# A change to a kernel

A Trainium2 kernel in raw Bass. Each change is traced through the code before it is run; then its result is given, and at the end why.

## The inputs

The reference program's inputs, by name, type and shape:

~~~text
x: float32 [8, 1024, 128]
adj: float32 [8, 1024, 1024]
L0_gnn_W_t: float32 [128, 128]
L0_gnn_b_t: float32 [128]
L0_gnn_W_h: float32 [128, 128]
L0_gnn_theta: float32 [128, 128]
L0_ffn_Wr: float32 [128, 8]
L0_ffn_W1s: float32 [128, 512]
L0_ffn_b1s: float32 [512]
L0_ffn_W2s: float32 [512, 128]
L0_ffn_b2s: float32 [128]
L0_ffn_W1p: float32 [8, 128, 512]
L0_ffn_b1p: float32 [8, 512]
L0_ffn_W2p: float32 [8, 512, 128]
L0_ffn_b2p: float32 [8, 128]
L1_gnn_W_lin: float32 [128, 128]
L1_gnn_b_lin: float32 [128]
L1_gnn_W_q: float32 [128, 128]
L1_gnn_W_k: float32 [128, 128]
L1_gnn_ln_g: float32 [128]
L1_gnn_ln_b: float32 [128]
L1_ffn_W_fx: float32 [512, 128]
L1_ffn_b_fx: float32 [512]
L1_ffn_W_x: float32 [512, 128]
L1_ffn_b_x: float32 [512]
L1_ffn_W_slice: float32 [64, 64]
L1_ffn_b_slice: float32 [64]
L1_ffn_temperature: float32 [1, 8, 1, 1]
L1_ffn_hy_in_w: float32 [1168, 512]
L1_ffn_hy_conv_w: float32 [640, 3]
L1_ffn_hy_conv_b: float32 [640]
L1_ffn_hy_dt_bias: float32 [8]
L1_ffn_hy_A_log: float32 [8]
L1_ffn_hy_D: float32 [8]
L1_ffn_hy_fcD_w: float32 [8, 512]
L1_ffn_hy_norm_w: float32 [512]
L1_ffn_hy_out_w: float32 [512, 512]
L1_ffn_out_w: float32 [128, 512]
L1_ffn_out_b: float32 [128]
~~~

## The kernel

This version passes the check below. Parts that the changes do not touch are left out, as marked.

~~~python
import concourse.bass as bass
from concourse import mybir
from contextlib import ExitStack
fp32 = mybir.dt.float32
fp32r = mybir.dt.float32r
ALU = mybir.AluOpType
ACT = mybir.ActivationFunctionType
AX = mybir.AxisListType
P = 128
B, N, D = 8, 1024, 128
T = N // P
HALF = 512
# ... lines 13 to 892 left out
def is_graph(i):
    return 0 <= i < B
# ... lines 895 to 904 left out
def attention_gnn_stage(nc, x_in, ys, slots, kept, X, W, x_out, adjT, b_lin, ln_g, ln_b, ident, gathered,
                        done_sems):
    with ExitStack() as ctx:
# ... lines 908 to 937 left out
        dg_psum, ds_ready, deg_ready, raw_ready = sem("dg_psum"), sem("ds_ready"), sem("deg_ready"), sem("raw_ready")
        qk_ready, xs_ready = sem("qk_ready"), sem("xs_ready")
        y_psum, yT_ready, yg_ready = sem("y_psum"), sem("yT_ready"), sem("yg_ready")
        shifted, out_ready = sem("shifted"), sem("out_ready")
        dve_step = sem("dve_step")
        block = ctx.enter_context(nc.Block())
        full = side_counts()
        by_head = lambda a: a.rearrange("p t (h c) -> p t h c", h=HEADS)
        quarter = lambda a: a.rearrange("p (t n) -> p t n", n=P)
        flat = lambda a: a.rearrange("p t d -> p (t d)")
        row = lambda b: b.rearrange("(a n) -> a n", a=1).to_broadcast([P, D])
        cols = lambda half: slice(half * HALF, (half + 1) * HALF)
        tiles = lambda half: slice(half * 4, half * 4 + 4)
        def wait_multiplied(eng, g):
            eng.wait_ge(ah_dve, g + 1)
        @block.sync
        def _(sp):
            def load_adj(g):
                if g >= B * STEPS:
                    return
                i, n = divmod(g, STEPS)
                half, t = divmod(n, T)
                if g >= ADJ_BUFS:
                    wait_multiplied(sp, g - ADJ_BUFS)
                sp.dma_start(A[g % ADJ_BUFS][:, :], adjT[i, t * P:(t + 1) * P, cols(half)]).then_inc(adj_loaded[g % ADJ_BUFS], 16)
            def load_x(i):
                sp.wait_ge(side_full, full["xn1", i - 1])
                sp.dma_start(X[:, :, :], tiled(x_in[i])).then_inc(x_loaded, 16)
            def keep_x(i):
                sp.wait_ge(x_ready, i)
                sp.dma_start(tiled(kept[i]), X[:, :, :]).then_inc(x_kept, 16)
            for g in range(2):
                load_adj(g)
            load_x(1)
            for dst, src in ((bias, b_lin), (gain, ln_g), (shift, ln_b)):
                sp.dma_start(dst[:, :], row(src)).then_inc(w_loaded, 16)
            for i in range(B + 2):
                for n in range(STEPS):
                    load_adj(STEPS * i + n + 2)
                    if n == stats_step(i) and is_graph(i + 1):
                        keep_x(i + 1)
                    if n == 2 and is_graph(i - 2):
                        wait(sp, out_ready, i - 2)
                        sp.dma_start(R[:, :, :], tiled(kept[i - 2])).then_inc(r_loaded, 16)
                    if n == 11 and is_graph(i + 2):
                        load_x(i + 2)
                    if n == 15 and is_graph(i - 2):
                        sp.wait_ge(out_ready, i - 1)
                        sp.dma_start(tiled(x_out[i - 2]), Y[:, :, :]).then_inc(stored, 16)
            sp.wait_ge(stored, 16 * B)
        @block.gpsimd
        def _(pool):
            limit = pool.to_reg(ROUTED * G - 1)
            pool.memset(power[:, :], -0.5).then_inc(consts, 1)
            pool.memset(ones[:, :], 1.0).then_inc(consts, 1)
            pool.wait_ge(consts, 1)
            wide = lambda a: a[:, :].unsqueeze(1).to_broadcast([P, T, D])
            def root(i, half):
                pool.wait_ge(deg_ready, 2 * i + half + 1)
                pool.tensor_tensor(raw[:, tiles(half), :], deg[:, tiles(half), :], power[:, :].rearrange(
                    "p (t h) -> p t h", h=HEADS)[:, tiles(half), :], ALU.pow).then_inc(raw_ready, 1)
            def gather(i, part):
                if is_graph(i):
                    wait(pool, x_ready, i - 1)
                    for m in part:
                        k, t = divmod(m, T)
                        pool.indirect_dma_start(
                            Gt[k][:, t, :], None, ys,
                            bass.IndirectOffsetOnAxis(ap=slots[:, k, T * i + t:T * i + t + 1], axis=0),
                            bounds_check=limit).then_inc(gathered, 16)
            def combine(i):
                pool.wait_ge(gathered, 256 * i + 256)
                pool.tensor_tensor(Gt[0][:, :, :], Gt[0][:, :, :], Gt[1][:, :, :], ALU.add).then_inc(pair_ready, 1)
                pool.wait_ge(pair_ready, i)
                pool.wait_ge(x_loaded, 16 * i)
                pool.tensor_tensor(X[:, :, :], X[:, :, :], Gt[0][:, :, :], ALU.add).then_inc(x_ready, 1)
            gather(1, range(16))
            combine(1)
            norm_in.power(pool, power, 0, 0)
            gather(2, range(10))
# ... lines 1018 to 1028 stand in the diff
                gather(i + 2, range(4))
                if is_graph(i + 1):
                    norm_in.power(pool, power, i, i % 2)
                if is_graph(i - 1):
                    root(i - 1, 1)
                gather(i + 2, range(4, 8))
                if is_graph(i - 2):
                    pool.wait_ge(w_loaded, 48)
                    pool.wait_ge(r_loaded, 16 * (i - 1))
                    pool.tensor_tensor(R[:, :, :], R[:, :, :], wide(shift), ALU.add).then_inc(shifted, 1)
                    norm_y.power(pool, power, i - 2, i % 2)
                gather(i + 2, range(8, 16))
                if is_graph(i):
                    root(i, 0)
                if is_graph(i + 2):
                    combine(i + 2)
            for done in done_sems:
                pool.sem_clear(done)
        @block.tensor
        def _(pe):
            pe.wait_ge(consts, 2)
            def scores(i, n):
                g = STEPS * i + n
                half, t = divmod(n, T)
                if n == 0:
                    pe.wait_ge(qk_ready, 4 * i + 2)
                if n == T // 2:
                    pe.wait_ge(qk_ready, 4 * i + 3)
                if n == T:
                    pe.wait_ge(qk_ready, 4 * i + 4)
                wait(pe, att_ready, g)
                for h in range(HEADS):
                    rows = slice(h * HD, (h + 1) * HD)
                    mm = pe.matmul(S[:, h, :], K[rows, t * P:(t + 1) * P], Q[rows, cols(half)], start=True, stop=True)
                mm.then_inc(s_psum, 1)
            def products(i, n):
                half, t = divmod(n, T)
                if n == 0:
                    pe.wait_ge(xs_ready, 2 * i + 1)
                if n == T // 2:
                    pe.wait_ge(xs_ready, 2 * i + 2)
                if t == 0 and i > 0:
                    pe.wait_ge(yT_ready, NH * (i - 1) + half + 1)
                ah = AH[(STEPS * i + n) % UNITS]
                for h in range(HEADS):
                    mm = pe.matmul(YA[h * HD:(h + 1) * HD, half, :], XT[:, t, h * HD:(h + 1) * HD], ah[:, h, :],
                                   start=(t == 0), stop=(t == T - 1))
                mm.then_inc(y_psum, 1)
            def degrees(i, n):
                g = STEPS * i + n
                half, t = divmod(n, T)
                if t == 0:
                    wait(pe, ds_ready, NH * i + half)
                wait_multiplied(pe, g)
                ah = AH[g % UNITS]
                for h in range(HEADS):
                    mm = pe.matmul(DG[h * HD:(h + 1) * HD, :], ones[:, :], ah[:, h, :], start=(t == 0), stop=(t == T - 1))
                if t == T - 1:
                    mm.then_inc(dg_psum, 1)
            def side(what, i):
                count = full[what, i]
                wait(pe, side_free, count - 1)
                half = int(what[-1])
                if what[:-1] == "deg":
                    pe.wait_ge(ds_ready, NH * i + half + 1)
                    for c in range(4):
                        mm = pe.transpose(M[:, c * P:(c + 1) * P], DS[:, c * P:(c + 1) * P], ident[:, :])
                elif what[:-1] == "y":
                    pe.wait_ge(yT_ready, NH * i + half + 1)
                    for c in range(4):
                        mm = pe.transpose(M[:, c * P:(c + 1) * P], YT[:, (4 * half + c) * P:(4 * half + c + 1) * P], ident[:, :])
                elif what[:-1] == "xn":
                    wait(pe, xn_ready, i)
                    for c in range(4):
                        mm = pe.transpose(M[:, c * P:(c + 1) * P], X[:, 4 * half + c, :], ident[:, :])
                elif what[:-1] == "x":
                    for c in range(4):
                        mm = pe.matmul(M[:, c * P:(c + 1) * P], xnT[:, (4 * half + c) * P:(4 * half + c + 1) * P], W[:, 2, :],
                                       start=True, stop=True)
                else:
# ... lines 1109 to 1176 left out
        def _(dve):
# ... lines 1178 to 1183 left out
                dve.tensor_tensor(ah[:, :, :], ah[:, :, :], A[g % ADJ_BUFS][:, :].unsqueeze(1).to_broadcast([P, HEADS, HALF]),
                                  ALU.mult).then_inc(ah_dve, 1)
            def stats_x(i):
                dve.wait_ge(x_ready, i)
                norm_in.stats(dve, X, i - 1, (i - 1) % 2)
            def apply_x(i):
                dve.wait_ge(x_kept, 16 * i)
                norm_in.apply(dve, X, X, i - 1, (i - 1) % 2).then_inc(xn_ready, 1)
            def read_degrees(i, half):
                dve.wait_ge(side_full, full[f"deg{half}", i])
                found = M[:, :].rearrange("p (c h k) -> p c h k", c=4, h=HEADS)[:, :, :, 0]
                wait(dve, raw_ready, 2 * i + half - 1)
                dve.tensor_scalar(deg[:, tiles(half), :], found, 1.1754944e-38, None, ALU.max).then_inc(deg_ready, 1)
                dve.tensor_scalar(mask[:, tiles(half), :], found, 0.0, None, ALU.is_gt).then_inc(side_free, 1)
            def scale_X(i, half):
                dve.wait_ge(raw_ready, 2 * i + half + 1)
                dve.wait_ge(side_free, full[f"deg{half}", i])
                d = dis[i % 2]
                chain.link(dve.tensor_tensor(d[:, tiles(half), :], raw[:, tiles(half), :], mask[:, tiles(half), :], ALU.mult))
                if i > 0:
                    dve.wait_ge(y_psum, STEPS * (i - 1) + T + 4 * half + 4)
                dve.tensor_tensor(by_head(XT[:, tiles(half), :]), by_head(XR[:, tiles(half), :]),
                                  d[:, tiles(half), :].unsqueeze(3).to_broadcast([P, 4, HEADS, HD]),
                                  ALU.mult).then_inc(xs_ready, 1)
            def scale_Y(i, half):
                dve.wait_ge(side_full, full[f"y{half}", i])
                if half == 0:
                    wait(dve, stored, 16 * i)
                dve.tensor_tensor(by_head(Y[:, tiles(half), :]), by_head(quarter(M[:, :])),
                                  dis[i % 2][:, tiles(half), :].unsqueeze(3).to_broadcast([P, 4, HEADS, HD]),
                                  ALU.mult).then_inc(side_free, 1)
            def stats_y(i):
                dve.wait_ge(side_free, full["y1", i])
                norm_y.stats(dve, Y, i, i % 2)
            def gain_Y(i):
                for t in range(T):
                    ins = dve.scalar_tensor_tensor(out=Y[:, t, :], in0=Y[:, t, :], scalar=norm_y.mean[i % 2][:, t:t + 1],
                                                   in1=gain[:, :], op0=ALU.subtract, op1=ALU.mult)
                ins.then_inc(yg_ready, 1)
            def finish(i):
                dve.wait_ge(yg_ready, i + 1)
                dve.wait_ge(shifted, i + 1)
                dve.wait_ge(norm_y.rstd_ready, i + 1)
                for t in range(T):
                    ins = dve.scalar_tensor_tensor(out=Y[:, t, :], in0=Y[:, t, :], scalar=norm_y.rstd[i % 2][:, t:t + 1],
                                                   in1=R[:, t, :], op0=ALU.mult, op1=ALU.add)
                ins.then_inc(out_ready, 1)
            def leak(a):
                return dve.scalar_tensor_tensor(out=a, in0=a, scalar=0.01, in1=a, op0=ALU.mult, op1=ALU.max)
            def leak_qk(dst, i, name):
                dve.wait_ge(side_free, full[name, i])
                leak(dst[:, cols(int(name[-1]))]).then_inc(qk_ready, 1)
            def make_X(i, half):
                if i == 0:
                    dve.wait_ge(w_loaded, 48)
                dve.wait_ge(side_full, full[f"x{half}", i])
                wait(dve, xs_ready, 2 * i)
                dve.tensor_tensor(XR[:, tiles(half), :], quarter(M[:, :]), bias[:, :].unsqueeze(1).to_broadcast([P, 4, D]),
                                  ALU.add).then_inc(side_free, 1)
                dve.wait_ge(side_free, full[f"x{half}", i])
                chain.step(leak(flat(XR[:, tiles(half), :])))
            leak_qk(Q, 0, "q0")
            leak_qk(K, 0, "k0")
            for i in range(B + 2):
                for n in range(STEPS):
                    if n == 2 and is_graph(i - 1):
                        read_degrees(i - 1, 1)
                    if n == 3 and is_graph(i - 2):
                        scale_Y(i - 2, 0)
                    if n == 5 and is_graph(i - 2):
                        scale_Y(i - 2, 1)
                    if n in (6, 7) and is_graph(i):
                        make_X(i, n - 6)
                    if n == 10 and is_graph(i):
                        read_degrees(i, 0)
                    if is_graph(i):
                        multiply(STEPS * i + n)
                    if n == stats_step(i) and is_graph(i + 1):
                        stats_x(i + 1)
                    if n == 1 and is_graph(i):
# ... lines 1264 to 1270 stand in the diff
                    if n == 5 and is_graph(i - 2):
                        stats_y(i - 2)
                    if n == 8 and is_graph(i - 2):
                        gain_Y(i - 2)
                    if n == 9 and is_graph(i - 2):
                        finish(i - 2)
                    if n == 12 and is_graph(i + 1):
                        leak_qk(Q, i + 1, "q0")
                    if n == 14 and is_graph(i + 1):
                        leak_qk(K, i + 1, "k0")
                    if n == 15 and is_graph(i):
                        scale_X(i, 0)
SH, SP_, G_N = 8, 64, 64
INNER = SH * SP_
KT = INNER // P
NS = 64
CONV_K = 3
IN_PROJ = 2 * INNER + 2 * NS + 2 * SH
LAG = 4
SW_BUFS = 6
def slicing_stage(nc, x_in, W_x, b_xT, W_sliceT, b_slice, temperature, W_fxT, b_fx, ident, SWT, ST, scratch):
    with ExitStack() as ctx:
        sb = lambda name, shape, dt=fp32: ctx.enter_context(nc.sbuf_tensor("s_" + name, shape, dt))
        ps = lambda name, shape: ctx.enter_context(nc.psum_tensor("s_" + name, shape, fp32))
        sem = lambda name: ctx.enter_context(nc.semaphore("s_" + name))
        wx = scratch[0:SP_, 0:SH * P].rearrange("c (h d) -> c h d", h=SH)
        bx = scratch[0:SP_, SH * P:2 * SH * P].rearrange("c (h d) -> c h d", h=SH)
        bxc, wsl = sb("bxc", [SP_, SH]), sb("wsl", [SP_, G_N])
        bsl, temp = sb("bsl", [P, G_N]), sb("temp", [P, SH])
        Wc, bias = sb("Wc", [P, INNER]), sb("bias", [P, INNER])
        wfx, bfx = sb("wfx", [P, INNER]), sb("bfx", [1, INNER])
        power = sb("power", [P, T])
        X = ST[:, 0:KT // 2, :, :].rearrange("p k b g -> p (k b g)").rearrange("p (t d) -> p t d", t=T)
        xn = [sb(f"xn{u}", [P, T, D + 1]) for u in range(2)]
        xnT = [sb(f"xnT{u}", [P, N]) for u in range(2)]
        SW = [sb(f"SW{k}", [P, SH, G_N]) for k in range(SW_BUFS)]
        top = [sb(f"top{u}", [P, SH]) for u in range(2)]
        total, inv = sb("total", [P, SH]), [sb(f"inv{u}", [P, SH]) for u in range(2)]
        sn = sb("sn", [P, KT])
        xs = ST[:, KT // 2:KT, :, :].rearrange("p k b g -> p (k b g)")[:, 0:KT * (D + 1)].rearrange("p (k d) -> p k d", k=KT)
        snT = sb("snT", [1, KT, B, P])
        XST = scratch[:, 0:KT * B * P].rearrange("p (k b j) -> p k b j", k=KT, b=B)
        shift = [sb(f"shift{u}", [P, T]) for u in range(2)]
        TP = ps("TP", [P, T, P])
        LG = [ps(f"LG{u}", [P, INNER]) for u in range(2)]
        XS = ps("XS", [P, KT, 256])
        SP_T = [ps(f"SPT{u}", [P, KT, P]) for u in range(2)]
        shift_ready = sem("shift_ready")
        w_loaded, consts, x_loaded = sem("w_loaded"), sem("consts"), sem("x_loaded")
        norm_in = LayerNorm(sb, sem)
        xn_ready, xnT_psum, xnT_ready = sem("xn_ready"), sem("xnT_psum"), sem("xnT_ready")
        lg_psum, lg_read, centred = sem("lg_psum"), sem("lg_read"), sem("centred")
        top_ready, exp_ready, inv_ready, sw_ready = sem("top_ready"), sem("exp_ready"), sem("inv_ready"), sem("sw_ready")
        sw_used, swT_ready = sem("sw_used"), sem("swT_ready")
        xs_ready, xsT_psum, xsT_ready, st_psum, st_ready = (
            sem("xs_ready"), sem("xsT_psum"), sem("xsT_ready"), sem("st_psum"), sem("st_ready"))
        dve_step = sem("dve_step")
        block = ctx.enter_context(nc.Block())
        LOADS = 7
        SETUP_STEPS = 4
        def over_graphs(body):
            for i in range(B):
                body(i, i % 2, i == 0, i == B - 1)
        @block.sync
        def _(sp):
            row = lambda b, parts: b.rearrange("(a n) -> a n", a=1).to_broadcast([parts, b.shape[0]])
            sp.dma_start(wx, W_x.rearrange("(h c) d -> c h d", c=SP_)).then_inc(w_loaded, 16)
            sp.dma_start(bxc[:, :], b_xT).then_inc(w_loaded, 16)
            sp.dma_start(wsl[:, :], W_sliceT).then_inc(w_loaded, 16)
            sp.dma_start(bsl[:, :], row(b_slice, P)).then_inc(w_loaded, 16)
            sp.dma_start(temp[:, :], row(temperature.rearrange("a h b c -> (a h b c)"), P)).then_inc(w_loaded, 16)
            sp.dma_start(wfx[:, :], W_fxT).then_inc(w_loaded, 16)
            sp.dma_start(bfx[:, :], row(b_fx, 1)).then_inc(w_loaded, 16)
            def load_x(i):
                wait(sp, xn_ready, T * i)
                sp.dma_start(X[:, :, :], tiled(x_in[i])).then_inc(x_loaded, 16)
            for i in range(B):
                load_x(i)
        @block.gpsimd
        def _(pool):
# ... lines 1351 to 2023 left out
~~~

## The check

Each version is built for the chip and then run in the instruction-level simulator with its race detector on. The run must end, and the outputs must be finite and agree with the reference within bounds. A version can fail by a data race, a semaphore race, a deadlock, NaN or inf, wrong values, a read of memory that it has not written, or a refusal by the build. The simulator fills memory that was never written with NaN and refuses most reads of bytes that still belong to an earlier tile.

## Change 1, to the kernel above

~~~diff
--- before.py
+++ after.py
@@ -1018,11 +1018,9 @@
             root(0, 0)
             gather(2, range(10, 16))
             combine(2)
-            gather(3, range(2))
             root(0, 1)
-            gather(3, range(2, 8))
             norm_in.power(pool, power, 1, 1)
-            gather(3, range(8, 16))
+            gather(3, range(16))
             root(1, 0)
             combine(3)
             for i in range(2, B + 2):
@@ -1264,7 +1262,7 @@
                         leak_qk(K, i, "k1")
                     if n == 2 and is_graph(i):
                         leak_qk(Q, i, "q1")
-                    if n == 4 and is_graph(i - 1):
+                    if n == (5 if i == 1 else 4) and is_graph(i - 1):
                         scale_X(i - 1, 1)
                     if n == max(4, stats_step(i) + 2) and is_graph(i + 1):
                         apply_x(i + 1)
~~~

### Trace

1. Hunk 1, Pool queue before the loop: `gather(3, range(2))` and `gather(3, range(2, 8))` go, and `gather(3, range(8, 16))` becomes `gather(3, range(16))` after `norm_in.power(pool, power, 1, 1)`. It touches `Gt[0]`, `Gt[1]`, `slots`, `gathered`, and a wait on `x_ready`. Hunk 2, DVE queue: for i == 1 only, `scale_X(0, 1)` moves from n=4 to n=5. It touches `dis[0]`, `raw`, `mask`, `XR`, `XT`, `raw_ready`, `xs_ready` and the chain.

2. Are all pieces of graph 3 still gathered once? Before: 0-1, 2-7, 8-15, sixteen DMAs. After: m=0..15, with k=0,1 and t=0..7. Each adds 16, so 256. `combine(3)` waits `gathered` for 256*3+256 = 1024, four graphs of 256 counting graph 0. The total is unchanged.

3. May a gather overwrite `Gt` while `combine(2)` reads it? `wait(pool, x_ready, i - 1)` gives x_ready >= 2, reached by the second add of `combine(2)`, which reads `Gt[0]`. The first add reads `Gt[1]` and is covered by `pair_ready` >= 2 before it. The wait travels with the gather call. Graph 2's DMAs were complete at `gathered` >= 768, so no two graphs mix on that semaphore.

4. What did the removed gathers' x_ready wait protect on Pool? `root(0, 1)` now directly follows the X add of `combine(2)`. It reads `deg` half 1 and `power`, and writes `raw` half 1; X and Gt are untouched. The Trainium skill's GPSIMD page warns that consecutive Pool instructions are no barrier between the cores, but no bytes are shared here. `deg` is covered by `deg_ready` >= 2; `power` by `consts` >= 1 together with the earlier unchanged uses. `norm_in.power(…, 1, 1)` uses statistics that `stats_x(2)` makes after `dve.wait_ge(x_ready, 2)`; its body is left out, but its order after `root(0, 1)` is unchanged.

5. Can delaying the gathers form a cycle? The Pool order of compute remains combine(2), root(0,1), power(1,1), root(1,0), combine(3). The sixteen gathers now stand behind power(1,1), as the last eight already did. `gathered` is waited on only in `combine` in the printed lines, and the one for graph 3 already stood behind power(1,1). So no printed waiter gains a dependency.

6. Hunk 2, DVE trip i=1. n=2: `read_degrees(0, 1)` increments deg_ready to 2. n=4: multiply(20). n=5: multiply(21), then `scale_X(0, 1)`. It waits raw_ready >= 2, from root(0,1), whose own wait is deg_ready 2. Could `apply_x(2)` now precede it? If `stats_step(1)` <= 2, apply_x(2) is at n=4. It then needs power(1,1), which stands behind root(0,1), not behind scale_X. That closes.

7. Is `XR` overwritten too early? `make_X(1, 0)` is at n=6, and waits `xs_ready` >= 2. `scale_X(0, 0)` at i=0, n=15 gives 1; scale_X(0,1) at n=5 gives 2, ahead of n=6 in the same queue. One more step later would have blocked; n=5 does not.

8. Other buffers of scale_X(0,1): `mask` half 1 is next written by read_degrees(1,1) at i=2, n=2; half 0 by read_degrees(1,0) at i=1, n=10. `raw` half 1 is rewritten by root(1,1), which needs deg_ready 4. `dis[0]` is next written by scale_X(2,0) at i=2, n=15. Its reader scale_Y(0,·) comes at i=2, n=3 and 5. All remain after the moved call. `XT` half 1 has no earlier graph's reader, hence no y_psum wait at i=0.

9. Can PE block? `products(0, 4)` waits xs_ready >= 2, which now requires multiply(21). If PE queued products(0,4) ahead of scores(1,5), a cycle would follow. The PE main loop is left out, so the lag is not printed. Bounds: the old n=4 position already required scores(20) ahead of products(0,4). At the other end, scale_Y(0,1) at i=2, n=5 waits for products(0,15), its yT copy and transposes, after multiply(36). These allow a lag with room for one step, but do not prove it. The AH ring size `UNITS` is also not printed.

10. Trips i>=2 keep n=4. The last, i=8, runs scale_X(7,1) at n=4 as before. `chain.link` is called in the same order on the queue as before; its body is left out.

11. No printed access loses its order. The riskiest access is the write of `XR` by make_X(1,0), closed by `wait(dve, xs_ready, 2 * i)` with scale_X(0,1) one step ahead. The remaining risk is a deadlock at products(0,4) through the unprinted PE lag. The forecast is a pass.

Verdict before the run: it passes the check (chance of passing: 86 in 100).

### Result

The version passed the check. It also gave the right result on a Trainium2 chip.

## Why change 1 passed

A near version deadlocked:

~~~text
DeadlockException: Deadlock detected!
simulate(): machine quiescent with 42 timeline(s) still parked — deadlock:
  core 0 I-10154: parked on SemWait { wait: SyncWait { sync_type: semaphore, id: 225, ant_name: Some("c_deg_ready"), wait_mode: sem_ge_imm, wait_value: Some(3), wait_reg: None }, receive_overhead_ns: 35 }
  core 0 I-10723: parked on SemWait { wait: SyncWait { sync_type: semaphore, id: 228, ant_name: Some("c_xs_ready"), wait_mode: sem_ge_imm, wait_value: Some(2), wait_reg: None }, receive_overhead_ns: 29 }
[cut]
~~~

From that version to this one:

~~~diff
--- before.py
+++ after.py
@@ -1263,5 +1263,5 @@
                     if n == 2 and is_graph(i):
                         leak_qk(Q, i, "q1")
-                    if n == (7 if i == 1 else 4) and is_graph(i - 1):
+                    if n == (5 if i == 1 else 4) and is_graph(i - 1):
                         scale_X(i - 1, 1)
                     if n == max(4, stats_step(i) + 2) and is_graph(i + 1):
~~~

The easiest place to break is the DVE queue in trip i=1. At n=6 `make_X(1, 0)` runs `wait(dve, xs_ready, 2 * i)`, that is `xs_ready` >= 2. The first increment comes from `scale_X(0, 0)` at i=0, n=15; the second comes only from `scale_X(0, 1)`. With `n == (5 if i == 1 else 4)` that call stands ahead of the wait in the same queue.

In the near version `(7 if i == 1 else 4)` puts it behind the wait, which asks for an increment that DVE would issue itself only later. The message shows I-10723 parked on `c_xs_ready` at 2. That is likely the wait in `products(0, 4)`, though `make_X(1, 0)` waits for the same value. I-10154, parked on `c_deg_ready` at 3, matches `root(1, 0)`, whose increment comes from `read_degrees(1, 0)` at n=10, behind the blocked point.

The deciding rule comes from the code: an increment must not stand behind its own wait in one queue. The moved gathers keep sixteen DMAs for graph 3, so `combine(3)` still reaches 1024, and `wait(pool, x_ready, i - 1)` still guards `Gt`. The version also gave the right result on the chip.

The trace in hindsight. The forecast was right. Step 7 decided it: it placed `scale_X(0, 1)` at n=5, ahead of the `xs_ready` >= 2 wait at n=6, and noted that one step later would block. The near version's 7 lies past that bound; 6 was not run. Step 9 rested on the left-out PE main loop and on `UNITS`; the pass settles that the PE lag leaves room for the one-step delay. Steps 4 and 10 rested on the unprinted bodies of `norm_in.power`, `stats` and `chain.link`; the pass shows no fault there.

To carry over. When a call that increments a semaphore is moved later in an unrolled engine queue, find the first wait on that count in the same queue and check, trip by trip and in the order of the `if` lines, that the call still comes before it.
